# A change to a kernel

A Trainium2 kernel in raw Bass. Each change is traced through the code before it is run; then its result is given, and at the end why.

## The inputs

From the reference program:

~~~python
kernel_name = 'mk_gnn_preln_d4_gnn_r8_81ebe8'
~~~

The reference program's inputs, by name, type and shape:

~~~text
x: float32 [12500, 64]
src: int32 [212500]
dst: int32 [212500]
edge_attr_64: float32 [212500, 64]
edge_weight: float32 [212500]
L0_gnn_weight: float32 [16, 64]
L0_gnn_gamma: float32 [64]
L0_gnn_beta: float32 [64]
L1_gnn_weight: float32 [64, 64]
L1_gnn_bias: float32 [64]
L2_gnn_W1: float32 [64, 64]
L2_gnn_b1: float32 [64]
L2_gnn_W2: float32 [64, 64]
L2_gnn_b2: float32 [64]
L3_gnn_u: float32 [16, 64]
L3_gnn_W1a: float32 [128, 64]
L3_gnn_g1a: float32 [64]
L3_gnn_b1a: float32 [64]
L3_gnn_W1b: float32 [64, 64]
L3_gnn_g1b: float32 [64]
L3_gnn_b1b: float32 [64]
L3_gnn_W2a: float32 [192, 64]
L3_gnn_g2a: float32 [64]
L3_gnn_b2a: float32 [64]
L3_gnn_W2b: float32 [64, 64]
L3_gnn_g2b: float32 [64]
L3_gnn_b2b: float32 [64]
~~~

## The kernel

This version passes the check below. Parts that the changes do not touch are left out, as marked.

~~~python
from contextlib import ExitStack
import concourse.bass as bass
from concourse import mybir
F32 = mybir.dt.float32
# ... lines 5 to 10 stand in the diff
ENG = mybir.EngineType
P = 128
N = 12500
E = 212500
D = 64
NB = -(-N // P)
NP = NB * P
LAST = N - (NB - 1) * P
NT = -(-E // P)
VALID = E - (NT - 1) * P
CH = 16
RING = 128
CHUNKS = RING // CH
UNIT = RING
TP = -(-NT // UNIT) * UNIT
ROUNDS = TP // UNIT
PAD = NP
LAG = 96
KS = TP + LAG
assert NT + NB - 1 <= KS
KC = -(-KS // P)
TS = 1760
GRAN = 4
assert TS * P >= E + (GRAN - 1) * NB + NB * (P - 1) and TS % 160 == 0
TRASH = TS * P
TSS = TS + -(-(TP * P - E) // P)
KT = -(-TS // P)
LEAST = -(-E // P)
GROUPS_D = 576
assert GROUPS_D * P * GRAN >= E + (GRAN - 1) * NB * NB + GRAN * NB * (P - 1)
TD = GROUPS_D * GRAN
TSX = -(-TS // P) * P
BLANK_ROW = TS * P
AIMED = 660
KD = -(-AIMED // P)
PARTS = 3 * D
ROW2 = PARTS // 2 + 2
ROW3 = D
BODY_D = 24
BODIES_D = GROUPS_D // GRAN // BODY_D
GRAM_TILES = 12
TARGET_BANKS = 7
GRAM_TP = GROUPS_D // GRAN * GRAM_TILES
ROWS_N = GRAM_TP * P
assert ROWS_N >= E + (GRAN - 1) * NB + 2 * GRAN * P
ROWA = D + 1
BODY = 160
BODIES = TS // BODY
CB = 8
DEEP = 5
NOWHERE = NP - 1
LOW = 1e30
TAIL = 32
LOADS = 48
SLACK = 32
EARLY = SLACK - 4
PAIRS_EARLY = 56
BANK_COUNT = 8
BANK = 512
SPARE = NB + 2
BUCKETS = NB + 1
RW = D + 1
REC_LANE, REC_DST, REC_HID, REC_ATTR = RW, RW + 1, RW + 2, RW + 2 + D
REC = REC_ATTR + D
FIRST = RW + 2
SB = 16
Q = NB // 2
GP = 7
GROUPS = Q // GP
EPS = 1e-5
ACT_BUCKETS = 60
BOTH = 2 * SPARE * RW
EXT = 3644
NODE = NB * RW
ARENA = 31104
WEIGHTS = ("hamilton", "l1", "l2a", "l2b", "l3_h", "l3_b", "l3_x", "l3_agg", "l3_out")
VECTORS = ("gamma", "beta", "l2_b1", "l2_b2", "l3_u", "g2a", "b2a", "g2b", "b2b", "scale", "shift")
ROWS = ("l1_bias", "g1a", "b1a", "g1b", "b1b")
class Memory:
    pass
SERIAL = []
def new_semaphore(nc, name):
    SERIAL.append(name)
    return nc.alloc_semaphore(name=f"{name}_{len(SERIAL)}")
def sems(nc, *names):
    return {n: new_semaphore(nc, n) for n in names}
def ring(nc, name, n):
    return [new_semaphore(nc, f"{name}{i}_") for i in range(n)]
def node_rows(ap, lo, hi):
    return ap[lo * P:hi * P, :].rearrange("(b p) f -> p b f", p=P)
def allocate(nc, ctx):
    def sb(name, shape, dt=F32):
        return ctx.enter_context(nc.sbuf_tensor(name, shape, dt))
    def dram(name, shape, dt=F32):
        return nc.dram_tensor(name, shape, dt).ap()
    m = Memory()
    m.x = sb("x_nodes", [P, NB, D])
    arena = sb("arena", [P, ARENA])
    m.both = arena[:, 0:BOTH]
    m.pair = m.both[:, 0:NB * 2 * D].rearrange("p (b f) -> p b f", b=NB)
    m.ext = arena[:, BOTH:BOTH + EXT]
    m.h = arena[:, BOTH + EXT:BOTH + EXT + NODE].rearrange("p (b f) -> p b f", b=NB)
    m.work = arena[:, BOTH + EXT + NODE:BOTH + EXT + 2 * NODE]
    half = SPARE * D
    m.support = m.both[:, 0:half]
    m.row_ring = arena[:, half:half + RING * D].bitcast(I16)
    m.pair_ring = [arena[:, half + RING * D + i * (CH // 2 * P):half + RING * D + (i + 1) * (CH // 2 * P)] for i in range(2)]
    top = BOTH + EXT
    m.z_ring = arena[:, top:top + RING * D]
    m.out_ring = arena[:, top + RING * D:top + RING * D + 2 * CH * REC]
    assert top + RING * D + 2 * CH * REC <= ARENA
    at = BANK_COUNT * 3 * RW
    m.part_sums = arena[:, 0:at].rearrange("p (b f) -> p b f", b=BANK_COUNT)
    m.rings = arena[:, at:at + 3 * DEEP * SB * FIRST]
    at += 3 * DEEP * SB * FIRST
    m.onehot16 = arena[:, at:at + DEEP * SB * P // 2].bitcast(BF16).rearrange("p (c h f s) -> p c h f s", c=DEEP, f=P, s=CB)
    at += DEEP * SB * P // 2
    assert at <= top + NODE
    at = SPARE * PARTS // 2
# ... lines 130 to 135 stand in the diff
    m.message = arena[:, at:at + 5 * SB * D].rearrange("p (c t f) -> p c t f", c=5, f=D)
    m.attr_rows = arena[:, at + 5 * SB * D:at + 10 * SB * D].rearrange("p (c t f) -> p c t f", c=5, f=D)
    at += 10 * SB * D
    m.reached = arena[:, at:at + 12 * P // 2].bitcast(BF16).rearrange("p (c e f) -> p c e f", c=2, e=6)
    at += 12 * P // 2
    assert at <= ARENA
    at = NB * (PARTS + 1)
    m.sums2 = arena[:, 0:at].rearrange("p (b f) -> p b f", f=PARTS + 1)
    m.ring2 = arena[:, at:at + 3 * SB * ROW2].rearrange("p (c t f) -> p c t f", c=3, f=ROW2)
    at += 3 * SB * ROW2
    m.ring_attr = arena[:, at:at + 3 * 3 * CB * ROWA]
    at += 3 * 3 * CB * ROWA
    m.onehot2 = arena[:, at:at + SB * P].bitcast(BF16).rearrange("p (c h f s) -> p c h f s", c=2, f=P, s=CB)
    at += SB * P
    attr_onehot = arena[:, at:at + CB * P // 2]
    assert at + CB * P // 2 <= ARENA
    at = NB * PARTS
    m.sums3 = arena[:, 0:at].rearrange("p (b f) -> p b f", f=PARTS)
    m.ring3 = arena[:, at:at + 9 * SB * D]
    at += 9 * SB * D
    m.onehot3 = arena[:, at:at + SB * P].bitcast(BF16).rearrange("p (c h f s) -> p c h f s", c=2, f=P, s=CB)
    assert at + SB * P <= ARENA
    m.sums = m.both[:, 0:SPARE * RW]
    at = SPARE * RW
    m.fourth_recs = arena[:, at:at + 5 * CB * REC_ATTR]
    m.fourth_ring = arena[:, at + 5 * CB * REC_ATTR:at + 5 * CB * REC_ATTR + 40 * RW]
    assert at + 5 * CB * REC_ATTR + 40 * RW <= top
    m.onehot8 = m.work[:, 0:4 * CB * P].rearrange("p (c s f) -> p c s f", c=4, s=CB)
    m.together = (m.ext[:, 0:GP * P], m.ext[:, GP * P:2 * GP * P])
    m.turned = (m.ext[:, 2 * GP * P:3 * GP * P], m.ext[:, 3 * GP * P:4 * GP * P])
    m.signs, m.wu = m.ext[:, TP:TP + P], m.ext[0:D, TP + P:TP + 2 * P]
    m.counted = (m.ext[:, 0:2 * GP * RW], m.ext[:, 2 * GP * RW:4 * GP * RW])
    tables = sb("edge_tables", [P, 4 * TP])
    m.ew, m.bucket = tables[:, 0:TP], tables[:, TP:2 * TP]
    m.pack = tables[:, 2 * TP:4 * TP].rearrange("p (t a) -> p t a", a=2)
    at = 0
    m.dst_sorted = tables[:, at:at + TSX]
    at += TSX
    m.lanes_sorted = tables[:, at:at + TSX // 2].bitcast(BF16)
    at += TSX // 2
    m.numbers16 = tables[:, at:at + CB * P // 2].bitcast(BF16).rearrange("p (f s) -> p f s", s=CB)
    at += CB * P // 2
    m.lanes_target = tables[:, at:at + TD // 2].bitcast(BF16)
    at += TD // 2
    m.granule = tables[:, at:at + AIMED].bitcast(I32)
    m.found = tables[:, at + AIMED:at + 2 * AIMED]
    m.block_at = tables[:, at + AIMED:at + AIMED + GROUPS_D]
    m.granule_no = tables[:, at + 2 * AIMED:at + 3 * AIMED]
    free = at + 2 * AIMED
    assert free + AIMED <= 4 * TP
    m.group_ends = m.granule_no
    m.group_steps = tables[:, at - TD // 2:at - TD // 2 + AIMED * 3 // 2].bitcast(BF16).rearrange("p (k n) -> p k n", n=3)
    assert AIMED * 3 <= TD
    m.onehot_attr = [part.bitcast(BF16).rearrange("p (f s) -> p f s", s=CB) for part in (attr_onehot, tables[:, free:free + CB * P // 2])]
    m.attr_parts = [tables[:, TSX + n * PARTS:TSX + (n + 1) * PARTS] for n in range(2)]
    m.lanes_attr = tables[:, TSX + 2 * PARTS:TSX + 2 * PARTS + 2 * CB // 2].bitcast(BF16).rearrange("p (c s) -> p c s", c=2)
    m.gram_ring = [tables[:, free:free + GRAM_TILES * D], tables[:, TSX:TSX + GRAM_TILES * D]]
    assert free + GRAM_TILES * D <= 4 * TP and GRAM_TILES * D <= TSX // 2
    m.plan = sb("target_plan", [P, KC * P], I32)
    m.sorted_block = m.plan[96:97, :]
    m.sorted_bank = m.plan[32:33, :]
    m.target_block, m.target_bank, m.target_row = m.plan[0:1, 0:KD * P], m.plan[64:65, 0:KD * P], m.plan[0:1, KD * P:2 * KD * P]
    assert 2 * KD * P <= KC * P
    m.tiles_upto = sb("tiles_upto", [P, NB], I32)
    m.last_tile = sb("last_tile", [P, NB], I32)
    m.target_upto = sb("target_upto", [P, NB], I32)
    m.attr_upto = sb("attr_upto", [P, NB], I32)
    m.blank_record = sb("blank_record", [P, REC])
    m.sorted_i = sb("sorted_i", [P, 2, KT], I32)
    m.idx = sb("idx", [P, RING], I32)
    m.place = sb("place", [P, 2 * CH])
    m.place_i = [sb(f"place_i{i}", [P, CH], I32) for i in range(3)]
    m.counters = sb("counters", [P, BUCKETS])
    m.onehot = sb("onehot", [P, 4, P])
    m.junk = sb("junk", [P, 2, P])
    m.gram = sb("gram", [D, RW])
    m.turned_gram = sb("turned_gram", [P, RW])
    m.scale_row, m.shift_row = sb("scale_row", [P, 2 * D]), sb("shift_row", [P, 2 * D])
    m.row = {n: sb(f"row_{n}", [P, D]) for n in ROWS}
    m.valid, m.twice, m.u0 = sb("valid", [P, 1]), sb("twice", [P, 1]), sb("u0", [D, 1])
    m.share = sb("share", [P, 1])
    m.zero = sb("zero", [P, P])
    m.ident = sb("ident", [P, P])
    m.upto = sb("upto", [P, P])
    m.upto16, m.from16, m.ident16, m.iota16 = (sb(f"{n}16", [P, P], BF16) for n in ("upto", "from", "ident", "iota"))
    m.base16 = sb("base16", [P, SPARE], BF16)
    m.lane_no = sb("lane_no", [P, 1])
    m.marks = sb("marks", [P, 4, 2, P], BF16)
    m.ones = sb("ones", [P, P])
    m.fold = sb("fold_halves", [P, P])
    m.iota_row = sb("iota_row", [P, P])
    m.block_base = sb("block_base", [P, SPARE])
    m.block_part = sb("block_part", [P, SPARE])
    m.dout = sb("degree_out", [P, NB])
    m.din = sb("degree_in", [P, NB])
    m.small = sb("small", [P, 6 * D])
    m.stat = sb("stat", [P, NB])
    m.stat2 = sb("stat2", [P, NB])
    m.w = {n: sb(f"w_{n}", [P, P]) for n in WEIGHTS}
    m.w1a, m.w1a_ea = sb("w1a", [P, D]), sb("w1a_attr", [D, D])
    m.w_pair = sb("w_pair", [P, P])
    m.col = {n: sb(f"col_{n}", [P, 1]) for n in VECTORS}
    m.banks = ctx.enter_context(nc.psum_tensor("banks", [P, 8 * 512], F32))
    m.psum = [m.banks[:, i * 512:(i + 1) * 512] for i in range(8)]
# ... lines 240 to 245 stand in the diff
    m.expanded3 = dram("expanded3", (TS * P + GRAN, ROW3))
    m.sorted = dram("sorted_edges", (TSS * P, REC))
    m.table = dram("node_table", (NP, D))
    return m
def constants(nc, m):
    with ExitStack() as ctx:
        s = sems(nc, "iotas", "blank")
        block = ctx.enter_context(nc.Block())
        @block.gpsimd
        def _(pool):
            g = nc.gpsimd
            g.iota(m.iota_row[:, :], pattern=[[1, P]], base=0, channel_multiplier=0,
                   allow_small_or_imprecise_dtypes=True)
            g.iota(m.block_base[:, :], pattern=[[P, SPARE]], base=0, channel_multiplier=0,
                   allow_small_or_imprecise_dtypes=True)
            g.iota(m.block_part[:, :], pattern=[[P, SPARE]], base=0, channel_multiplier=1,
                   allow_small_or_imprecise_dtypes=True)
            pool.wait_ge(s["blank"], 4)
            g.affine_select(out=m.ident[:, :], in_=m.ident[:, :], compare_op=ALU.not_equal, fill=1.0,
                            base=0, pattern=[[-1, P]], channel_multiplier=1)
            g.affine_select(out=m.upto[:, :], in_=m.ones[:, :], compare_op=ALU.is_gt, fill=0.0,
                            base=0, pattern=[[1, P]], channel_multiplier=-1)
            for shift in (-D, 0, D):
                part = g.affine_select(out=m.fold[:, :], in_=m.fold[:, :], compare_op=ALU.not_equal, fill=1.0,
                                       base=shift, pattern=[[-1, P]], channel_multiplier=1)
                part.then_inc(s["iotas"], 1)
                pool.wait_ge(s["iotas"], (shift + D) // D + 1)
        @block.vector
        def _(dve):
            v = nc.vector
            v.memset(m.ident[:, :], 0.0).then_inc(s["blank"], 1)
            v.memset(m.ones[:, :], 1.0).then_inc(s["blank"], 1)
            v.memset(m.fold[:, :], 0.0).then_inc(s["blank"], 1)
            v.memset(m.x[:, NB - 1, :], 0.0).then_inc(s["blank"], 1)
            v.memset(m.zero[:, :], 0.0)
            v.memset(m.marks.rearrange("p a b f -> p (a b f)"), 0.0)
            for w in m.w.values():
                v.memset(w[:, :], 0.0)
            v.memset(m.w_pair[:, :], 0.0)
            v.memset(m.signs[:, :], 0.0)
            v.memset(m.valid[:, :], 1.0)
            v.memset(m.twice[0:D, :], 1.0)
            v.memset(m.twice[D:P, :], 2.0)
            v.memset(m.share[0:D, :], Q * P / N)
            v.memset(m.share[D:P, :], (N - Q * P) / N)
def plan_edges(nc, m, a):
    with ExitStack() as ctx:
        s = sems(nc, "src_in", "dst_in", "ew_in", "flat_in", "ends_in", "x_in", "numbers", "rows16", "rows_out",
                 "keys", "tiles", "plan_out", "plan_in", "narrow", "bias", "less", "less_act", "halved", "hist",
                 "summed", "tiles_of", "upto_known", "blank", "lane", "ended", "rows", "filled", "loaded", "u_done")
        sb = lambda name, shape, dt=F32: ctx.enter_context(nc.sbuf_tensor(name, shape, dt))
        tile_at = sb("tile_at", [P, KT])
        step_no = sb("step_no", [P, KC])
        tile_of = sb("tile_of", [P, KC])
        blk_of, past = sb("blk_of", [P, KC]), sb("past", [P, KC])
        rows_i = sb("rows_i", [P, 3, KC], I32)
        ended = sb("ended", [P, KT])
        tiles_i, tiles_f = sb("tiles_i", [P, 2], I32), sb("tiles_f", [P, 1])
        wide_tiles = sb("wide_tiles", [P, P])
        less = sb("less", [P, BUCKETS + 1])
        hist = sb("hist", [P, BUCKETS])
        bias = sb("bias", [P, BUCKETS])
# ... lines 308 to 323 left out
        def _(sp):
            sp.dma_start(src_i, a["src_t"]).then_inc(s["src_in"], 16)
            sp.dma_start(ends_i, a["dst_t"][P - 1:P, :].rearrange("a t -> (a t)").partition_broadcast(P)).then_inc(s["ends_in"], 16)
# ... lines 327 to 372 left out
        def _(dve):
# ... lines 374 to 383 left out
            v.tensor_copy(m.lane_no[:, :], m.block_part[:, 0:1])
# ... lines 385 to 453 left out
            v.tensor_copy(blk, ended[:, :]).then_inc(s["rows"], 1)
            dve.wait_ge(s["rows"], 1)
            v.tensor_scalar(bank, blk, BANK_COUNT - 1, None, ALU.bitwise_and).then_inc(s["rows"], 1)
# ... lines 457 to 471 left out
def layer_norm(nc, m, degrees=None, table=None, copy=None):
    with ExitStack() as ctx:
# ... lines 474 to 476 left out
        to = h if table is None else centred
# ... lines 478 to 511 left out
        def _(act):
# ... lines 513 to 521 left out
            if copy is not None:
                for n, part in enumerate(halves):
                    act.wait_ge(s["normed"], n + 1)
                    nc.scalar.activation(copy[:, part, :], to[:, part, :], ACT.Copy)
# ... lines 526 to 538 left out
def after(u, n=0):
# ... lines 540 to 556 left out
    rows = to.rearrange("p (b f) -> p b f", f=D)
# ... lines 558 to 560 left out
def node_product(nc, m, sources, weight, put, rows=None, low_beyond=False):
    with ExitStack() as ctx:
# ... lines 563 to 597 left out
        def _(act):
            def body(i, n):
                g = 2 * i + n
                act.wait_ge(s["product"], two_before(g))
                for b, (lo, hi) in enumerate(BANKS):
                    act.wait_ge(s["turned"], after(g, b + 1))
                    nc.scalar.activation(m.turned[n][:, lo * P:hi * P], m.psum[n * 2 + b][:, 0:(hi - lo) * P],
                                         ACT.Copy).then_inc(s["columns"], 1)
# ... lines 606 to 624 left out
        if rows is not None:
            @block.sync
            def _(sp):
                table = m.table.rearrange("(b p) f -> p b f", p=P)
                size = 2 * GP
                def store(at, ready):
                    sp.wait_ge(s["put"], ready)
                    settle(sp)
                    sp.dma_start(table[:, bass.ds(at, size), :], rows[:, bass.ds(at * D, size * D)].rearrange("p (b f) -> p b f", f=D)
                                 ).then_inc(s["kept"], 16)
                with sp.Fori(0, GROUPS - 1) as g:
                    store(g * size, after(g, 2))
                if low_beyond:
                    sp.wait_ge(s["low"], 2)
                store((GROUPS - 1) * size, after(GROUPS - 1, 2))
# ... lines 640 to 666 left out
def scatter_by_source(nc, m, a):
    with ExitStack() as ctx:
# ... lines 669 to 682 left out
        QUAD = 4
        quads = RING // QUAD
        bank_of = lambda n: 5 + n % 2
        @block.sync
        def _(sp):
            def rows(i, c):
                sp.dma_start(m.row_ring[:, c * CH * P:(c + 1) * CH * P],
                             m.row_keys[bass.ds(i * (RING * P) + c * (CH * P), CH * P)].partition_broadcast(P)
# ... lines 691 to 694 left out
            def both(i, c):
# ... lines 696 to 698 left out
                sp.wait_ge(s["hid"], i * quads + (c + 1) * (CH // QUAD))
# ... lines 700 to 727 left out
        def _(dve):
# ... lines 729 to 740 left out
            def beats(i, first, ranks):
                blocks, slots = {}, {}
                def mark(j):
                    n = i * RING + j
                    v.tensor_scalar(m.marks[:, j % 4, 0, :], m.iota16[:, :], m.bucket[:, bass.ds(n, 1)], None, ALU.is_equal
# ... lines 746 to 748 left out
                def place(j):
# ... lines 750 to 753 left out
                    v.scalar_tensor_tensor(m.junk[:, j % 2, 0:BUCKETS], m.iota_row[:, 0:BUCKETS], m.bucket[:, bass.ds(n, 1)],
                                           rank, ALU.is_equal, ALU.mult,
                                           accum_out=m.place[:, j % (2 * CH):j % (2 * CH) + 1]).then_inc(s["placed"], 1)
                def aim(c):
# ... lines 758 to 765 left out
                    dve.wait_ge(s["row"], i * quads + c * (CH // QUAD) + PAIRS_EARLY)
                    dve.wait_ge(s["moved"], turn + 3)
                    v.scalar_tensor_tensor(m.idx[:, to:to + CH], lane, float(TSS), tile, ALU.mult, ALU.add).then_inc(s["idx"], 1)
                def match(j):
# ... lines 770 to 777 left out
                    v.tensor_scalar(m.onehot[:, j % 4, :], m.row_ring[:, bass.ds(slots[j] * P, P)],
                                    m.block_part[:, bass.ds(blocks[j], 1)], None, ALU.is_equal).then_inc(s["onehot"], 1)
                def add(j):
# ... lines 781 to 783 left out
                    dve.wait_ge(s["cleared"], i * quads + (LAG + 2 + j + QUAD - 1) // QUAD)
# ... lines 785 to 804 left out
        def _(pe):
# ... lines 806 to 820 left out
            def beats(i, first, with_pairs):
                blocks = {}
                for j in range(first, RING):
# ... lines 824 to 832 left out
                    if with_pairs and j % QUAD == 2:
                        n, c = j // QUAD, j // CH
                        if j < CH * c + QUAD:
                            pe.wait_ge(attr_in[c % 2], i * (8 * CHUNKS) + c // 2 * 16 + 16)
                        pe.wait_ge(s["row"], i * quads + n - 1 + PAIRS_EARLY)
                        for e in range(QUAD // 2):
                            pair = (QUAD // 2 * n + e) % (CH // 2)
# ... lines 840 to 851 left out
        def _(act):
            a_ = nc.scalar
            act.sem_inc(s["row"], PAIRS_EARLY)
            def quad(i, first=False):
                for n in range(quads):
                    j, q = QUAD * n, i * quads + n
                    t = i * RING + j
                    slot = j % (2 * CH)
                    z = m.z_ring[:, j * D:(j + QUAD) * D]
                    act.wait_ge(s["z_added"], t + QUAD - 1 + NB + SLACK)
                    for e in range(QUAD):
# ... lines 863 to 865 left out
                        done = a_.activation(out[:, slot + e, 0:D], z[:, e * D:(e + 1) * D], ACT.Copy,
                                             scale=m.ew[:, bass.ds(t + e, 1)])
                    done.then_inc(s["scaled"], 1)
                    a_.activation(out[:, slot:slot + QUAD, REC_LANE:REC_DST + 1], m.pack[:, bass.ds(t, QUAD), :], ACT.Copy)
                    act.wait_ge(s["hid"], q + 1)
                    a_.activation(out[:, slot:slot + QUAD, REC_HID:REC_HID + D],
                                  m.psum[bank_of(n)][:, 0:QUAD * D].rearrange("p (s f) -> p s f", f=D), ACT.Copy).then_inc(s["row"], 1)
                    act.wait_ge(s["scaled"], q + 1)
                    a_.activation(z, m.zero[:, 0:1].to_broadcast([P, QUAD * D]), ACT.Copy).then_inc(s["cleared"], 1)
# ... lines 875 to 882 left out
        def _(pool):
            pool.wait_ge(s["filled"], 16 * NB)
            with pool.Fori(0, ROUNDS) as i:
                for j in range(RING):
# ... lines 887 to 890 left out
                    if j % QUAD == 0:
                        pool.wait_ge(s["row"], i * quads + j // QUAD + 1 + PAIRS_EARLY)
# ... lines 893 to 898 left out
def sum_by_source(nc, m, sums):
    with ExitStack() as ctx:
# ... lines 901 to 904 left out
        assert chunks % DEEP == 0
# ... lines 906 to 928 left out
        def _(dve):
            v = nc.vector
            v.memset(m.banks[:, :], 0.0).then_inc(s["blank"], 1)
            v.memset(m.lanes_sorted[:, TS:TSX], -1.0)
            v.memset(m.dst_sorted[:, TS:TSX], float(NOWHERE))
# ... lines 934 to 937 left out
            with dve.Fori(0, BODIES) as i:
                for c in range(chunks):
# ... lines 940 to 948 left out
                    v.tensor_tensor(m.onehot16[:, c % DEEP, :, :, :], m.numbers16[:, :, :].unsqueeze(1).to_broadcast([P, SB // CB, P, CB]),
                                    lanes.rearrange("p (h s) -> p h s", s=CB).unsqueeze(2).to_broadcast([P, SB // CB, P, CB]),
                                    ALU.is_equal).then_inc(s["onehot"], 1)
# ... lines 952 to 974 left out
        def _(act):
            a = nc.scalar
            act.sem_inc(s["whole"], BANK_COUNT)
            for b in range(NB):
# ... lines 979 to 983 left out
                a.activation(m.part_sums[:, b % BANK_COUNT, :], m.banks[:, bank_of(b)], ACT.Copy).then_inc(s["copied"], 1)
                act.wait_ge(s["copied"], b + 1)
                a.activation(m.banks[:, bank_of(b)], m.zero[:, 0:1].to_broadcast([P, width]), ACT.Copy).then_inc(s["evacuated"], 1)
# ... lines 987 to 998 left out
def plan_targets(nc, m):
    with ExitStack() as ctx:
        s = sems(nc, "made", "turned", "numbers", "stored", "back", "clear", "known", "picked", "chosen")
        sb = lambda name, shape, dt=F32: ctx.enter_context(nc.sbuf_tensor(name, shape, dt))
# ... lines 1003 to 1006 left out
        wide, before, junk = m.both[0:NB, 10 * SPARE:10 * SPARE + P], whole(12), whole(13)
# ... lines 1008 to 1018 left out
        def _(dve):
# ... lines 1020 to 1059 left out
            v.sem_inc(s["stored"], 1)
# ... lines 1061 to 1065 left out
            link(v.tensor_copy(first, m.psum[6][:, 0:BUCKETS]))
            link(v.scalar_tensor_tensor(first, before, -float(GRAN * P), first, ALU.mult, ALU.add))
            link(v.tensor_copy(steps[:, 0:1], first[:, 0:1]))
            link(v.tensor_tensor(steps[:, 1:NB], first[:, 1:NB], first[:, 0:NB - 1], ALU.subtract))
            for c in range(KD):
                link(v.scalar_tensor_tensor(junk[:, 0:NB], before[:, 0:NB], group_no[:, c:c + 1], steps[:, 0:NB], ALU.is_le, ALU.mult,
                                            accum_out=row_of[:, c:c + 1]))
            link(v.scalar_tensor_tensor(row_of, group_no, float(GRAN * P), row_of, ALU.mult, ALU.add))
            link(v.tensor_scalar(rows_i[:, 2, :], row_of, float(ROWS_N - GRAN * P), None, ALU.min))
            link(v.tensor_copy(rows_i[:, 0, :], block_of))
            link(v.tensor_scalar(rows_i[:, 1, :], rows_i[:, 0, :], 147.0, None, ALU.mult))
            link(v.tensor_scalar(rows_i[:, 1, :], rows_i[:, 1, :], 10, None, ALU.arith_shift_right))
            link(v.scalar_tensor_tensor(rows_i[:, 1, :], rows_i[:, 1, :], -float(TARGET_BANKS), rows_i[:, 0, :], ALU.mult, ALU.add))
            link(v.tensor_scalar(rows_i[:, 1, :], rows_i[:, 1, :], float(BANK), None, ALU.mult))
            v.sem_inc(s["stored"], 1)
            dve.wait_ge(s["known"], 16)
            link(v.tensor_copy(rest, known.bitcast(I32)))
            v.tensor_scalar(picks, rest, m.lane_no[0:BUCKETS, :], None, ALU.is_equal).then_inc(s["picked"], 1)
            dve.wait_ge(s["chosen"], 4)
            dve.wait_ge(s["numbers"], 2)
            for n in range(2):
                cols = slice(n * half, (n + 1) * half)
                link(v.tensor_tensor(m.group_ends[0:BUCKETS, cols], m.psum[n][0:BUCKETS, 0:half], base[0:BUCKETS, cols], ALU.subtract))
                link(v.tensor_copy(steps_of(0)[:, cols], m.psum[2 + n][0:BUCKETS, 0:half]))
                link(v.tensor_tensor(rest[:, cols], m.psum[2 + n][0:BUCKETS, 0:half], steps_of(0)[:, cols], ALU.subtract))
                link(v.tensor_copy(steps_of(1)[:, cols], rest[:, cols]))
                link(v.tensor_tensor(steps_of(2)[:, cols], rest[:, cols], steps_of(1)[:, cols], ALU.subtract))
        @block.tensor
        def _(pe):
            pe.wait_ge(s["made"], 5)
            nc.tensor.transpose(m.psum[0][0:NB, 0:NB], held[:, 0:NB], m.ident[0:NB, 0:NB]).then_inc(s["turned"], 1)
            nc.tensor.transpose(m.psum[1][0:NB, 0:NB], upto[:, 0:NB], m.ident[0:NB, 0:NB]).then_inc(s["turned"], 1)
            nc.tensor.matmul(m.psum[2][0:NB, 0:NB], held[:, 0:NB], m.upto[0:NB, 0:NB], start=True, stop=True).then_inc(s["turned"], 1)
            pe.wait_ge(s["made"], 12)
            nc.tensor.matmul(m.psum[3][:, 0:BUCKETS], wide, m.upto[0:NB, 0:BUCKETS], start=True, stop=True).then_inc(s["turned"], 1)
            nc.tensor.matmul(m.psum[5][0:NB, 0:1], m.upto[0:NB, 0:NB], need_f, start=True, stop=True).then_inc(s["turned"], 1)
            nc.tensor.matmul(m.psum[6][:, 0:BUCKETS], m.ones[0:NB, :], upto[:, 0:BUCKETS], start=True, stop=True).then_inc(s["turned"], 1)
            pe.wait_ge(s["picked"], 1)
            for n in range(4):
                nc.tensor.matmul(m.psum[n][0:BUCKETS, 0:half], table[:, n // 2 * SPARE:n // 2 * SPARE + BUCKETS],
                                 picks[:, n % 2 * half:(n % 2 + 1) * half], start=True, stop=True).then_inc(s["chosen"], 1)
        @block.gpsimd
        def _(pool):
            nc.gpsimd.iota(group_no, pattern=[[P, KD]], base=0, channel_multiplier=1,
                           allow_small_or_imprecise_dtypes=True).then_inc(s["numbers"], 1)
            nc.gpsimd.iota(base, pattern=[[P, AIMED]], base=0, channel_multiplier=0,
                           allow_small_or_imprecise_dtypes=True).then_inc(s["numbers"], 1)
        @block.sync
        def _(sp):
            sp.wait_ge(s["stored"], 2)
            for r in range(3):
                sp.dma_start(m.target_rows_dram[r, :].rearrange("(c p) -> p c", p=P), rows_i[:, r, :],
                             allow_slow_non_contiguous=True).then_inc(s["back"], 16)
            sp.wait_ge(s["back"], 48)
            sp.dma_start(known.bitcast(I32), m.target_rows_dram[0, 0:AIMED].partition_broadcast(BUCKETS)).then_inc(s["known"], 16)
            for r, to in enumerate((m.target_block, m.target_bank, m.target_row)):
                sp.dma_start(to, m.target_rows_dram[r, :].rearrange("(a k) -> a k", a=1)).then_inc(s["back"], 16)
            sp.wait_ge(s["back"], 96)
def split_parts(nc, m, with_lanes):
    with ExitStack() as ctx:
        s = sems(nc, "high", "rest", "middle", "low", "lanes", "lanes_out", "stored", "blank")
        work = m.work[:, 0:NB * D].rearrange("p (b f) -> p b f", f=D)
# ... lines 1128 to 1133 stand in the diff
        @block.vector
        def _(dve):
            v = nc.vector
            v.memset(m.parts[:, NB:SPARE, :], 0.0).then_inc(s["blank"], 1)
            for n, rows in enumerate(halves):
                dve.wait_ge(s["high"], n + 1)
                v.tensor_tensor(rest[:, rows, :], work[:, rows, :], part(0, rows), ALU.subtract).then_inc(s["rest"], 1)
            for n, rows in enumerate(halves):
                dve.wait_ge(s["middle"], n + 1)
                v.tensor_tensor(part(2, rows), rest[:, rows, :], part(1, rows), ALU.subtract).then_inc(s["low"], 1)
        @block.scalar
        def _(act):
            a = nc.scalar
            for n, rows in enumerate(halves):
                a.activation(part(0, rows), work[:, rows, :], ACT.Copy).then_inc(s["high"], 1)
            for n, rows in enumerate(halves):
                act.wait_ge(s["rest"], n + 1)
                a.activation(part(1, rows), rest[:, rows, :], ACT.Copy).then_inc(s["middle"], 1)
            if with_lanes:
                for n in range(0, TSX, QUAD):
# ... lines 1154 to 1159 stand in the diff
                for n in range(0, TSX, P):
                    done = nc.tensor.matmul(m.psum[n // QUAD][:, n % QUAD:n % QUAD + P], m.lanes_sorted[:, n:n + P], m.ident16[:, :],
                                            start=True, stop=True)
                    if (n + P) % QUAD == 0 or n + P == TSX:
# ... lines 1164 to 1173 stand in the diff
        lanes_in = ring(nc, "lanes_in", 5)
        attr_in = ring(nc, "attr_in", 5)
        stored = ring(nc, "stored", 5)
        block = ctx.enter_context(nc.Block())
        chunks = BODY // SB
        assert chunks % 5 == 0 and chunks % 2 == 0
        records = m.sorted.rearrange("(p t) f -> p t f", p=P)
        to_dram = m.expanded2 if layer == 2 else m.expanded3
        quad = m.banks[:, :].rearrange("p (k c) -> p k c", c=BANK)
        out = m.row_out if layer == 2 else m.message
        out16 = m.row_out.rearrange("p c t f -> p (c t f)").bitcast(BF16).rearrange("p (c t f) -> p c t f", c=5, f=2 * ROW2)
        SET = 6
        FOUND = 2 * PARTS
        def sum_of(u, n):
            return quad[:, 2 * u:2 * u + 2, 0:2 * PARTS].rearrange("p k (t f) -> p k t f", f=PARTS)[:, :, :, n * D:(n + 1) * D]
        def rows_of(ring_, c, u):
            return ring_[:, c % 5, 4 * u:4 * u + 4, :].rearrange("p (k t) f -> p k t f", t=2)
# ... lines 1191 to 1197 stand in the diff
            def store(n, c):
                if layer == 2:
                    sp.wait_ge(s["put_act"], n * 2 + 2 + 2)
                    sp.wait_ge(s["put_dve"], n * 2 + 2 + 2)
                    sp.wait_ge(s["dst"], n + 1)
                else:
                    sp.wait_ge(s["row"], n * 4 + 4)
                settle(sp)
                sp.dma_start(to_dram[bass.ds(n * (SB * P), SB * P), :].rearrange("(t p) f -> p t f", p=P), out[:, c % 5, :, :]
                             ).then_inc(stored[c % 5], 16)
            def step(n, c, more):
                if more:
                    sp.wait_ge(s["turned"], n + 1)
                    settle(sp)
                    lanes(n + 5, c)
                if more == "all":
                    if layer == 3:
                        sp.wait_ge(s["added"], n * 4 + 4 + 4)
                        settle(sp)
                        attr(n + 5, c)
                store(n, c)
            sp.dma_start(to_dram[BLANK_ROW:BLANK_ROW + GRAN, :], m.zero[0:GRAN, 0:ROW2 if layer == 2 else ROW3]).then_inc(s["zeros"], 16)
            for c in range(5):
                lanes(c, c)
                if layer == 3:
                    attr(c, c)
            with sp.Fori(0, BODIES - 1) as i:
                for c in range(chunks):
                    step(i * chunks + c, c, "all")
            for c in range(chunks):
                step((BODIES - 1) * chunks + c, c, "all" if c < chunks - 5 else "lanes" if c == chunks - 5 else "")
            for c in range(5):
                sp.wait_ge(stored[c], 16 * (TS // SB // 5))
            sp.wait_ge(s["zeros"], 16)
        @block.vector
        def _(dve):
            v = nc.vector
            if layer == 2:
                v.memset(out16[:, :, :, PARTS:PARTS + 2].rearrange("p c t f -> p (c t) f"), 1.0).then_inc(s["blank"], 1)
                dve.wait_ge(s["blank"], 1)
            v.sem_inc(s["expanded"], 2 * 4)
            v.sem_inc(s["put_dve"], 2)
            v.sem_inc(s["taken"], 2)
            v.sem_inc(s["added"], 4)
            def turn(i, c):
# ... lines 1243 to 1249 stand in the diff
                dve.wait_ge(s["expanded"], n * 4 + 4)
                for e in range(SET):
                    v.tensor_scalar(m.reached[0:BUCKETS, c % 2, e, :], m.iota_row[0:BUCKETS, :], m.group_ends[0:BUCKETS, bass.ds(n * SET + e, 1)],
                                    None, ALU.is_ge).then_inc(s["reached"], 1)
            def take(i, c, u):
                n = i * chunks + c
                v.tensor_reduce(m.found[:, bass.ds(n * SET + u // 2 * (SET // 2), SET // 2)],
                                quad[:, 2 * u + 1, FOUND:FOUND + 3 * (SET // 2)].rearrange("p (e n) -> p e n", n=3), AX, ALU.add
                                ).then_inc(s["taken"], 1)
            def put(i, c, u):
                n = i * chunks + c
                dve.wait_ge(s["expanded"], n * 4 + u + 1 + 2 * 4)
                to = rows_of(out16, c, u)[:, :, :, 0:PARTS]
                v.tensor_copy(to, quad[:, 2 * u:2 * u + 2, 0:2 * PARTS].rearrange("p k (t f) -> p k t f", f=PARTS)).then_inc(s["put_dve"], 1)
                take(i, c, u)
            def add(i, c, u):
                n = i * chunks + c
                k = n * 4 + u
                dve.wait_ge(s["expanded"], k + 1 + 2 * 4)
                if u == 0:
                    dve.wait_ge(attr_in[c % 5], i * (chunks // 5 * 16) + c // 5 * 16 + 16)
                to, attr = rows_of(out, c, u), rows_of(m.attr_rows, c, u)
                v.tensor_tensor(to, sum_of(u, 0), attr, ALU.add).then_inc(s["summed"], 1)
                dve.wait_ge(s["summed"], 2 * k + 1)
                v.tensor_tensor(to, to, sum_of(u, 1), ALU.add).then_inc(s["summed"], 1)
                dve.wait_ge(s["summed"], 2 * k + 2)
                v.tensor_tensor(to, to, sum_of(u, 2), ALU.add).then_inc(s["added"], 1)
            def body(i, first):
                for c in range(chunks):
                    if first and c == 0:
                        turn(i, c)
                    turn(i, c + 1)
                    if layer == 2:
                        reach(i, c)
                    if not first or c >= 5:
                        dve.wait_ge(stored[c % 5], i * (chunks // 5 * 16) + c // 5 * 16)
                    for u in range(4):
                        if layer == 3:
                            add(i, c, u)
                        elif u % 2:
                            put(i, c, u)
            body(0, True)
            with dve.Fori(1, BODIES) as i:
                body(i, False)
            if layer == 2:
                dve.wait_ge(s["taken"], TS // SB * 2 + 2)
                dve.wait_ge(s["found"], 1)
                v.scalar_tensor_tensor(m.found, m.granule_no, float(GRAN), m.found, ALU.mult, ALU.add).then_inc(s["found"], 1)
                dve.wait_ge(s["found"], 2)
                v.tensor_scalar(m.granule, m.found, float(BLANK_ROW), None, ALU.min)
        @block.tensor
        def _(pe):
            parts = m.parts.rearrange("p b f -> p (b f)")
            with pe.Fori(0, BODIES) as i:
                for c in range(chunks):
                    n = i * chunks + c
                    pe.wait_ge(s["turned"], n + 1)
                    for u in range(4):
                        k = n * 4 + u
                        if u % 2 == 0:
                            numbers = run_values(nc, ENG.PE, m.sorted_block[:, bass.ds(n * SB + 4 * u, 8)], NB)
                        if layer == 3:
# ... lines 1312 to 1318 left out
                        for j in range(4):
                            done = nc.tensor.matmul(quad[:, 2 * u + j // 2, j % 2 * PARTS:(j % 2 + 1) * PARTS],
                                                    m.turned16[:, c % 2, (4 * u + j) * P:(4 * u + j + 1) * P],
# ... lines 1322 to 1333 left out
        def _(act):
            a = nc.scalar
            def body(i, first):
                for c in range(chunks):
                    n = i * chunks + c
                    if layer == 2 and (not first or c >= 5):
                        act.wait_ge(stored[c % 5], i * (chunks // 5 * 16) + c // 5 * 16)
                    for u in range(4):
# ... lines 1342 to 1345 left out
                        elif u % 2 == 0:
                            act.wait_ge(s["expanded"], n * 4 + u + 1 + 2 * 4)
                            a.activation(rows_of(out16, c, u)[:, :, :, 0:PARTS],
                                         quad[:, 2 * u:2 * u + 2, 0:2 * PARTS].rearrange("p k (t f) -> p k t f", f=PARTS),
                                         ACT.Copy).then_inc(s["put_act"], 1)
# ... lines 1351 to 1354 left out
        if layer == 2:
            @block.gpsimd
            def _(pool):
                def body(i, first):
                    for c in range(chunks):
                        if not first or c >= 5:
                            pool.wait_ge(stored[c % 5], i * (chunks // 5 * 16) + c // 5 * 16)
                        settle(pool)
                        nc.gpsimd.tensor_copy(m.row_out[:, c % 5, :, ROW2 - 1:ROW2],
# ... lines 1364 to 1370 left out
def sum_by_target(nc, m, a, layer):
    with ExitStack() as ctx:
# ... lines 1373 to 1396 left out
        rows = m.expanded2 if layer == 2 else m.expanded3
# ... lines 1398 to 1403 left out
        assert BODY_D % deep == 0 and BODY_D % aims == 0
        SHARE = NB // (BODIES_D + 1)
        assert SHARE * (BODIES_D + 1) == NB
        @block.sync
        def _(sp):
            attrs = a["attr_t"]
            size = GRAM_TILES * D
            if layer == 2:
                known = m.block_at.bitcast(I32)
                sp.dma_start(known, m.target_rows_dram[0, 0:GROUPS_D].partition_broadcast(P)).then_inc(s["known"], 16)
            with sp.Fori(0, BODIES_D) as i:
                for c in range(BODY_D):
                    n = i * BODY_D + c
                    if layer == 3:
                        sp.wait_ge(s["grammed"], n + 1)
                        settle(sp)
                        sp.dma_start(m.gram_ring[c % 2], attrs[:, bass.ds(n * size, size)]).then_inc(attr_in[c % 2], 16)
# ... lines 1421 to 1438 left out
        def _(dve):
# ... lines 1440 to 1453 left out
            def split_attr(i, c, half):
# ... lines 1455 to 1465 left out
                v.tensor_tensor(m.onehot_attr[u % 2], m.numbers16, lanes.unsqueeze(1).to_broadcast([P, P, CB]),
                                ALU.is_equal).then_inc(s["attr_onehot"], 1)
# ... lines 1468 to 1473 left out
            with dve.Fori(0, BODIES_D) as i:
                if layer == 2:
                    add_bias(i * SHARE)
                for c in range(BODY_D):
# ... lines 1478 to 1491 left out
                    v.tensor_tensor(onehot[:, c % 2, :, :, :], m.numbers16[:, :, :].unsqueeze(1).to_broadcast([P, SB // CB, P, CB]),
                                    lanes.rearrange("p (h s) -> p h s", s=CB).unsqueeze(2).to_broadcast([P, SB // CB, P, CB]),
                                    ALU.is_equal).then_inc(s["onehot"], 1)
# ... lines 1495 to 1548 left out
        def _(act):
            a_ = nc.scalar
            for b in range(NB):
# ... lines 1552 to 1560 left out
                a_.activation(sums[:, b, :], m.banks[:, bank:bank + width], ACT.Copy).then_inc(s["copied"], 1)
                if layer == 2:
                    if b >= 2:
                        act.wait_ge(attr_out[b % 2], b // 2 * 16)
                    a_.activation(m.attr_parts[b % 2], m.banks[:, bank + FIRST_ATTR:bank + used], ACT.Copy).then_inc(s["attr_copied"], 1)
# ... lines 1566 to 1568 left out
                a_.activation(m.banks[:, bank:bank + used], m.zero[:, 0:1].to_broadcast([P, used]), ACT.Copy).then_inc(s["evacuated"], 1)
# ... lines 1570 to 1586 left out
def gather_by_source(nc, m):
    with ExitStack() as ctx:
# ... lines 1589 to 1611 left out
        def _(dve):
# ... lines 1613 to 1622 left out
            def prepare(i, c):
# ... lines 1624 to 1629 left out
                v.tensor_tensor(m.onehot8[:, c % 4, :, :], lanes.unsqueeze(1).to_broadcast([P, CB, P]),
                                rec[:, tiles(c), REC_LANE:REC_LANE + 1].to_broadcast([P, CB, P]),
                                ALU.is_equal).then_inc(s["onehot"], 1)
# ... lines 1633 to 1674 left out
        def _(act):
# ... lines 1676 to 1681 left out
            nc.scalar.activation(m.gram[:, 0:RW], m.psum[GRAM][0:D, 0:RW], ACT.Copy)
# ... lines 1683 to 1696 left out
def load_parameters(sp, m, a, loaded):
# ... lines 1698 to 1701 left out
    rows = {"l1_bias": a["l1_bias"], "g1a": a["g1a"], "b1a": a["b1a"], "g1b": a["g1b"], "b1b": a["b1b"]}
# ... lines 1703 to 1709 left out
    for name, frm in rows.items():
        n += load(m.row[name][:, :], frm.partition_broadcast(P))
# ... lines 1712 to 1718 left out
    assert n == LOADS, n
# ... lines 1720 to 1732 left out
def columns_of(nc, m, terms, to, func=ACT.Copy, bias=None, stats=False):
    T = len(terms)
    assert T <= 2
    units = GROUPS * T
    with ExitStack() as ctx:
# ... lines 1738 to 1776 left out
        def _(act):
# ... lines 1778 to 1780 left out
            def copy(i, n):
# ... lines 1782 to 1784 left out
                for b, (lo, hi) in enumerate(BANKS):
# ... lines 1786 to 1788 left out
                    a.activation(part(g, lo, hi) if terms[t][1] is None else m.turned[n % 2][:, lo * P:hi * P],
                                 m.psum[n % 2 * 2 + b][:, 0:(hi - lo) * P], ACT.Copy).then_inc(s["columns"], 1)
# ... lines 1791 to 1806 left out
def product_of_columns(nc, m, frm, weight, to, bias=None, norm=None, stats=False):
    with ExitStack() as ctx:
# ... lines 1809 to 1825 left out
        def _(act):
            kw = {} if bias is None else {"bias": bias[:, :]}
            def body(i, n):
                g = 2 * i + n
                for b, (lo, hi) in enumerate(BANKS):
                    act.wait_ge(s["product"], after(g, b + 1))
                    settle(act)
                    nc.scalar.activation(to[:, bass.ds(g * (GP * P) + lo * P, (hi - lo) * P)],
                                         m.psum[n * 2 + b][:, 0:(hi - lo) * P],
                                         ACT.Copy if bias is None else ACT.Identity, **kw).then_inc(s["put"], 1)
# ... lines 1836 to 1848 left out
def add_columns(nc, m, frm, norm=None, out=None):
    with ExitStack() as ctx:
        s = sems(nc, "brought", "turned", "put", "stored")
# ... lines 1852 to 1873 left out
        if out is not None:
            @block.sync
            def _(sp):
                for g in range(GROUPS):
                    lo, hi = 2 * GP * g, min(2 * GP * (g + 1), NB - 1)
                    sp.wait_ge(s["put"], after(g, 2))
                    sp.dma_start(node_rows(out, lo, hi), m.x[:, lo:hi, :]).then_inc(s["stored"], 16)
                sp.dma_start(out[(NB - 1) * P:N, :], m.x[0:LAST, NB - 1, :]).then_inc(s["stored"], 16)
                sp.wait_ge(s["stored"], 16 * (GROUPS + 1))
# ... lines 1883 to 1993 left out
def norm_of_edge_input(nc, m):
    with ExitStack() as ctx:
# ... lines 1996 to 1999 left out
        size = 2 * GP * PARTS
        attr_parts = [m.work[:, 3 * P + n * size:3 * P + (n + 1) * size] for n in range(2)]
        left = m.pair[:, :, 0:D]
        @block.sync
        def _(sp):
            for g in range(GROUPS):
                if g >= 2:
                    sp.wait_ge(s["attr_summed"], g - 1)
                sp.dma_start(attr_parts[g % 2], m.attr_sums[:, g * size:(g + 1) * size]).then_inc(attr_in[g % 2], 16)
# ... lines 2009 to 2191 left out
    rows = np.zeros((ROWS_N, ROWA), np.float32)
# ... lines 2193 to 2218 left out
~~~

## The check

Each version is built for the chip and then run in the instruction-level simulator with its race detector on. The run must end, and the outputs must be finite and agree with the reference within bounds. A version can fail by a data race, a semaphore race, a deadlock, NaN or inf, wrong values, a read of memory that it has not written, or a refusal by the build. The simulator fills memory that was never written with NaN and refuses most reads of bytes that still belong to an earlier tile.

## Change 1, to the kernel above

~~~diff
--- before.py
+++ after.py
@@ -5,6 +5,7 @@
 BF16 = mybir.dt.bfloat16
 I32 = mybir.dt.int32
 I16 = mybir.dt.int16
+I8 = mybir.dt.int8
 ALU = mybir.AluOpType
 ACT = mybir.ActivationFunctionType
 AX = mybir.AxisListType.X
@@ -130,6 +131,9 @@
     m.parts = arena[:, 0:at].bitcast(BF16).rearrange("p (b f) -> p b f", f=PARTS)
     m.lane_rows = arena[:, at:at + 5 * SB * P // 2].bitcast(BF16).rearrange("p (c t) -> p c t", c=5)
     at += 5 * SB * P // 2
+    m.lane_bytes = m.lane_rows.rearrange("p c t -> p (c t)").bitcast(I8).rearrange("p (c t) -> p c t", c=10)[:, 0:5, :]
+    m.lane_bytes_out = arena[:, ARENA - TSX // 4:ARENA].bitcast(I8)
+    assert ARENA - TSX // 4 >= BOTH + EXT + 2 * NODE
     m.turned16 = arena[:, at:at + SB * P].bitcast(BF16).rearrange("p (c t) -> p c t", c=2)
     at += SB * P
     m.row_out = arena[:, at:at + 5 * SB * ROW2].rearrange("p (c t f) -> p c t f", c=5, f=ROW2)
@@ -240,6 +244,7 @@
     m.row_keys = dram("row_keys", (P * P * KC,), I16)
     m.plan_rows = dram("plan_rows", (5, KC * P), I32)
     m.lanes_dram = dram("lanes_dram", (TSX * P,), BF16)
+    m.lanes8_dram = dram("lanes8_dram", (TSX * P,), I8)
     m.target_rows_dram = dram("target_rows_dram", (3, KD * P), I32)
     m.attr_sums = dram("attr_sums", (P, NB * PARTS))
     m.expanded2 = dram("expanded2", (TS * P + GRAN, ROW2))
@@ -1128,6 +1133,7 @@
         rest = m.h[:, :, 0:D]
         part = lambda n, rows: m.parts[:, rows, n * D:(n + 1) * D]
         halves = (slice(0, NB // 2), slice(NB // 2, NB))
+        lane_bytes = m.lane_bytes_out
         lane_rows = m.lane_rows.rearrange("p c t -> p (c t)")[:, 0:TSX]
         QUAD = BANK
         block = ctx.enter_context(nc.Block())
@@ -1154,6 +1160,7 @@
                     act.wait_ge(s["lanes"], n // QUAD + 1)
                     size = min(QUAD, TSX - n)
                     a.activation(lane_rows[:, n:n + size], m.psum[n // QUAD][:, 0:size], ACT.Copy).then_inc(s["lanes_out"], 1)
+                    a.activation(lane_bytes[:, n:n + size], m.psum[n // QUAD][:, 0:size], ACT.Copy).then_inc(s["lanes_out"], 1)
         if with_lanes:
             @block.tensor
             def _(pe):
@@ -1164,10 +1171,12 @@
                         done.then_inc(s["lanes"], 1)
             @block.sync
             def _(sp):
-                sp.wait_ge(s["lanes_out"], -(-TSX // QUAD))
+                sp.wait_ge(s["lanes_out"], 2 * -(-TSX // QUAD))
                 sp.dma_start(m.lanes_dram.rearrange("(k t p) -> t k p", t=P, p=P), lane_rows.rearrange("t (k p) -> t k p", p=P)
                              ).then_inc(s["stored"], 16)
-                sp.wait_ge(s["stored"], 16)
+                sp.dma_start(m.lanes8_dram.rearrange("(k t p) -> t k p", t=P, p=P), lane_bytes.rearrange("t (k p) -> t k p", p=P)
+                             ).then_inc(s["stored"], 16)
+                sp.wait_ge(s["stored"], 32)
 def expand_by_source(nc, m, layer):
     with ExitStack() as ctx:
         s = sems(nc, "blank", "turned", "expanded", "put_act", "put_dve", "dst", "summed", "added", "row", "reached", "found", "taken", "zeros")
@@ -1191,7 +1200,8 @@
         @block.sync
         def _(sp):
             def lanes(n, c):
-                sp.dma_start(m.lane_rows[:, c % 5, :], m.lanes_dram[bass.ds(n * (SB * P), SB * P)].partition_broadcast(P)
+                to, rows = (m.lane_bytes, m.lanes8_dram) if layer == 2 else (m.lane_rows, m.lanes_dram)
+                sp.dma_start(to[:, c % 5, :], rows[bass.ds(n * (SB * P), SB * P)].partition_broadcast(P)
                              ).then_inc(lanes_in[c % 5], 16)
             def attr(n, c):
                 sp.dma_start(m.attr_rows[:, c % 5, :, :], records[:, bass.ds(n * SB, SB), REC_ATTR:REC]).then_inc(attr_in[c % 5], 16)
@@ -1243,7 +1253,8 @@
                 n = i * chunks + c
                 dve.wait_ge(lanes_in[c % 5], i * (chunks // 5 * 16) + c // 5 * 16 + 16)
                 dve.wait_ge(s["expanded"], n * 4 + 4)
-                v.tensor_scalar(m.turned16[:, c % 2, :], m.lane_rows[:, c % 5, :], m.lane_no[:, :], None, ALU.is_equal
+                rows = m.lane_bytes if layer == 2 else m.lane_rows
+                v.tensor_scalar(m.turned16[:, c % 2, :], rows[:, c % 5, :], m.lane_no[:, :], None, ALU.is_equal
                                 ).then_inc(s["turned"], 1)
             def reach(i, c):
                 n = i * chunks + c
~~~

### Trace

1. The hunks in order.
- Adds the name `I8`.
- `allocate`: `m.lane_bytes` is an int8 view over the `lane_rows` bytes, and `m.lane_bytes_out` is an int8 view of the last `TSX // 4` words of `arena`. An assert is added.
- `allocate`: new DRAM tensor `lanes8_dram`, TSX*P int8.
- `split_parts`: local name `lane_bytes`.
- `split_parts`, scalar: a second activation per PSUM bank 0..3 into `lane_bytes`, one more `lanes_out` increment each.
- `split_parts`, sync: the `lanes_out` wait is doubled, a second DMA goes to `lanes8_dram`, and the `stored` wait goes from 16 to 32.
- `expand_by_source`, `lanes`: layer 2 loads int8 rows into `lane_bytes`, layer 3 stays on bf16.
- `turn`: layer 2 reads `lane_bytes` into `turned16`.

2. Shapes. N=12500 gives NB=98, SPARE=100, RW=65, BOTH=13000, EXT=3644, NODE=6370. TSX = 14*128 = 1792. `at = SPARE*PARTS//2` = 9600. `lane_rows` spans words 9600..14720, which is 5*2048 bf16. Flattened and viewed as int8 it is 20480 elements per partition. With c=10, t is 2048 = SB*P, and `[:, 0:5, :]` gives five slots of 2048 bytes, words 9600..12160. Each slot holds one chunk's 2048 lanes. `parts` ends at 9600 and `turned16` starts at 14720, so neither neighbour is touched. The flatten, bitcast, split sequence is of the same form as `out16`.

3. `lane_bytes_out`: words 30656..31104, 448 words = 1792 bytes = TSX int8. The assert asks 30656 >= 13000+3644+12740 = 29384, which holds. Does the region meet something live in `split_parts`? `work` is 23014..29384, `h` is 16644..23014, `parts` is 0..9600, and `lane_rows[:, 0:TSX]` is 9600..10496. No overlap. Other users of the tail words are `out_ring`, 24836..31076, in the scatter, and `attr_onehot`, 18914+4704+4680+2048 = 30346 to 30858, in the layer 2 target sum. Both are temporaries of other phases: the first is consumed into `m.sorted` before lanes are sorted, and the second is first built after expansion. The new bytes are needed only until the DMA inside the same block is done, and `sp.wait_ge(s["stored"], 32)` ends that. Growth in SBUF is zero, since both are arena views.

4. The new activation. Source `m.psum[n // QUAD][:, 0:size]`, destination int8 SBUF. The Trainium skill, in its PSUM page, lets ScalarE read PSUM at any dtype, and restricts narrow dtypes only for writes into PSUM. This write goes to SBUF, so that restriction does not bite. A 1-byte operand may start at any byte; the starts are 0, 512, 1024 and 1536.
Sizes: n=0,512,1024 give 512, and n=1536 gives 256. The tensor loop writes n in steps of 128 up to 1664 and increments `lanes` after columns 512, 1024, 1536 and 1792, four times. Both activations follow the same `wait_ge(s["lanes"], n // QUAD + 1)`. Each bank is filled once, so no PE write can enter bank n//QUAD while the second activation still reads it. PE writes to bank n//QUAD+1 are in another bank.

5. Counts. `lanes_out` has 4 trips of 2 increments, so 8; `2 * -(-TSX // QUAD)` is 2*4 = 8. 8 is the total and only full completion satisfies it. Both DMA sources are therefore complete. `stored` is raised by 16 twice and waited at 32, the full sum, so no early engine completion of one DMA can pass for the other. `lanes_out` and `stored` are created per call, and with `with_lanes` false neither sync nor tensor block exists.

6. The second DMA. Source [128 partitions][14][128] bytes, destination `(k t p) -> t k p` with k=14, t=128, p=128: 14*128*128 = 229376 = TSX*P, every byte written. The last dim is contiguous. Dtypes are int8 on both sides, so there is no cast, which the Trainium skill's DMA page would require from GpSimd. The outermost dim is 128, so k=16 engines; 8 partitions times 14 runs is 112 descriptors each plus one, far below 65,535. Tile k*128+t lands at offset (k*128+t)*128, the same order as the bf16 tensor.

7. Values. Real lanes are 0..127, the numbers of `lane_no` = `block_part[:, 0:1]` (p). The tail columns are `memset(m.lanes_sorted[:, TS:TSX], -1.0)`. Both 0..127 and -1 fit int8 exactly, and the values are integers so rounding does not enter. A blank record's lane must also match no partition. If it were 128 or more, int8 conversion could turn it into 127 or a wrapped value. The line that fills `blank_record` is left out. The printed sentinel for lanes is -1, and -1 matches no partition in either dtype. This remains the one value not closed by a printed line.

8. The loads in layer 2. `lanes(c, c)` for c=0..4 primes slots 0..4 with chunks 0..4 from `lanes8_dram[n*2048, 2048]`. Destination and source are both 2048 int8 per partition. The DRAM bytes were written in `split_parts` and waited there before the block ended. The slot bytes overlay the old `lane_rows` output, words 9600..10496, whose DMA was also waited by the 32.
First trip: `turn(0,0)` waits `lanes_in[0]` >= 16. Middle, i=4, c=7: slot 2, wait 4*32+16+16 = 160, and chunk 47 is slot 2's tenth load, so 160 agrees. Reload: `sp.wait_ge(s["turned"], n + 1)` precedes `lanes(n+5, c)`, so chunk n's read of slot n%5 is done before the overwrite. Slots are disjoint, byte ranges 2048*c to 2048*(c+1), so chunk n+1's read of the next slot does not meet it.
Last: i=10, c=chunks-5=5, n=105 loads chunk 110, bytes 225280..227328, inside 229376. The last `turn(i, 10)` reads slot 0, waiting 10*32+32+16 = 368 = 23 loads, chunks 0,5,..,110, which is 23. Exact.

9. The vector read. `v.tensor_scalar(turned16, rows int8, lane_no fp32, is_equal)`: the Trainium skill's VectorE pages describe fp32 compute with integer operands converted, exact below 2^24. Thus int8 5 against fp32 5.0 gives 1, and -1 never matches. Output remains bf16 0/1. Losing the 16-bit perf mode changes time only. Both tensor and scalar are in SBUF, with one tensor input, so this instruction cannot be the first, two-input one of a quadrant hang.

10. Does layer 3 still find its data? It selects `m.lane_rows, m.lanes_dram`, whose writing DMA is kept unchanged. Layer 3's first loads rewrite full bf16 slots before `turn` reads them under `lanes_in`, so stale int8 bytes are not read as bf16. Closed.

11. Weighing. No race, count or bound fails. The riskiest new access is the layer 2 read of `lane_bytes` by `turn`, closed by the `lanes_in` wait in front and by the `turned` wait before the reload. What is left is the unseen blank lane value and the builder's acceptance of int8 as activation output and compare input, against which nothing printed speaks. The forecast is that it passes.

Verdict before the run: it passes the check (chance of passing: 87 in 100).

### Result

The version passed the check. It also gave the right result on a Trainium2 chip.

## Why change 1 passed

A near version failed with a data race:

~~~text
RaceCondition: Single-core race (core 0)
WRITE(arena) without proper synchronization with prior op READ(arena) which is DVE instruction #9782, but this WRITE is only synchronized with DVE instructions through #9781.
Prior Instruction I-24852 : DVE TensorTensor wait:S[middle_167]>=1 out=[dt.bfloat16@arena_set+128:[[62208, 128], [192, 49], [1, 64]]] in=[dt.float32@arena_set+16644:[[31104, 128], [65, 49], [1, 64]], dt.bfloat16@arena_set+64:[[62208, 128], [192, 49], [1, 64]]] op=AluOpType.subtract  update:S[low_168]++1
[cut]
~~~

From that version to this one:

~~~diff
--- before.py
+++ after.py
@@ -133,4 +133,6 @@
     at += 5 * SB * P // 2
     m.lane_bytes = m.lane_rows.rearrange("p c t -> p (c t)").bitcast(I8).rearrange("p (c t) -> p c t", c=10)[:, 0:5, :]
+    m.lane_bytes_out = arena[:, ARENA - TSX // 4:ARENA].bitcast(I8)
+    assert ARENA - TSX // 4 >= BOTH + EXT + 2 * NODE
     m.turned16 = arena[:, at:at + SB * P].bitcast(BF16).rearrange("p (c t) -> p c t", c=2)
     at += SB * P
@@ -1132,5 +1134,5 @@
         part = lambda n, rows: m.parts[:, rows, n * D:(n + 1) * D]
         halves = (slice(0, NB // 2), slice(NB // 2, NB))
-        lane_bytes = m.row_out.rearrange("p c t f -> p (c t f)")[:, 0:TSX // 4].bitcast(I8)
+        lane_bytes = m.lane_bytes_out
         lane_rows = m.lane_rows.rearrange("p c t -> p (c t)")[:, 0:TSX]
         QUAD = BANK
~~~

The fragile place is where `split_parts` puts the int8 lanes while `rest = m.h[:, :, 0:D]` is still being read. The scalar queue waits for `rest` counts up to 2, then goes to the lane copies; no printed scalar wait covers `low`, which the vector engine's last two subtractions raise.

`m.h` covers arena words 16644 to 23014. The passing version writes `m.lane_bytes_out`, words 30656 to 31104. The added assert requires the start to be at or past `BOTH + EXT + 2 * NODE`, 29384, so the bytes lie beyond `h` and `work`.

The near version used `m.row_out`, which starts at 14720 + 2048 = 16768. Its 448 words, 16768 to 17216, lie in the first half of `h`. The message names that read: DVE #9782, input at 16644 with row step 65 and 49 rows, raising `low_168`; the later write is synchronized only through #9781. The writer is cut from the message; it is likely the added int8 activation, since only its destination differs.

The deciding rule comes from the message and the code: a write over bytes another engine reads needs proper synchronization with that reader, such as a wait that covers it. The Trainium skill's overview likewise calls unsynced access to the same memory a hazard.

The trace in hindsight. Step 3 decided it: it set words 30656 to 31104 against `work` and `h` and found no overlap, which is what separates the two versions. It did not say that the scalar queue has no wait on `low`. The other counts recompute: 8 for `lanes_out`, 32 for `stored`, 160 and 368 for `lanes_in`, 229376 bytes in DRAM.



Step 3's claims about when `out_ring` and `attr_onehot` are live rest on the left-out order of the phases. Step 7 left the blank record's lane open, and step 11 the build's acceptance of int8; the pass and the correct chip result settle both for this input.

To carry over. When a copy gets a new destination inside a shared arena, compute its word range against every view another engine still reads in that phase, and check whether the writer waits on the last such read.
